# A change to a kernel

A Trainium2 kernel in raw Bass. Each change is traced through the code before it is run; then its result is given, and at the end why.

## The inputs

The reference program's inputs, by name, type and shape:

~~~text
x: float32 [4, 64, 64, 128]
L0_conv_cv1_w: float32 [64, 64]
L0_conv_cv1_g: float32 [64]
L0_conv_cv1_b: float32 [64]
L0_conv_in_proj_w: float32 [256, 64]
L0_conv_dw_w: float32 [3, 3, 1, 128]
L0_conv_dw_b: float32 [128]
L0_conv_x_proj_w: float32 [4, 36, 128]
L0_conv_dt_w: float32 [4, 128, 4]
L0_conv_dt_b: float32 [4, 128]
L0_conv_A_logs: float32 [512, 16]
L0_conv_Ds: float32 [512]
L0_conv_ln_g: float32 [128]
L0_conv_ln_b: float32 [128]
L0_conv_out_proj_w: float32 [64, 128]
L0_conv_cv2_w: float32 [64, 64]
L0_conv_cv2_g: float32 [64]
L0_conv_cv2_b: float32 [64]
L0_conv_bn0_g: float32 [64]
L0_conv_bn0_b: float32 [64]
L0_conv_c1_w: float32 [3, 3, 64, 64]
L0_conv_c1_b: float32 [64]
L0_conv_bn1_g: float32 [64]
L0_conv_bn1_b: float32 [64]
L0_conv_c2_w: float32 [3, 3, 64, 64]
L0_conv_c2_b: float32 [64]
L0_conv_bn2_g: float32 [64]
L0_conv_bn2_b: float32 [64]
L0_conv_c3_w: float32 [64, 64]
L0_conv_c3_b: float32 [64]
L0_conv_cv_w: float32 [64, 64]
L0_conv_cv_g: float32 [64]
L0_conv_cv_b: float32 [64]
L0_conv_cv3_w: float32 [128, 128]
L0_conv_cv3_g: float32 [128]
L0_conv_cv3_b: float32 [128]
L1_attn_w_attn: float32 [128, 384]
L1_attn_w_proj: float32 [128, 128]
L1_ffn_router_w: float32 [128, 8]
L1_ffn_router_b: float32 [8]
L1_ffn_expert_w: float32 [8, 128, 128]
L1_ffn_expert_b: float32 [8, 128]
~~~

## The kernel

This version passes the check below. Parts that the changes do not touch are left out, as marked.

~~~python
import numpy as np
from contextlib import ExitStack
import concourse.bass as bass
from concourse import mybir
F32 = mybir.dt.float32
BF16 = mybir.dt.bfloat16
ALU = mybir.AluOpType
ACT = mybir.ActivationFunctionType
AX = mybir.AxisListType
ds = bass.ds
P = 128
IMAGES, SIDE, CH = 4, 64, 128
HALF = CH // 2
TOK = SIDE * SIDE
BANK = 512
# ... lines 16 to 18 left out
TILES = TOK // P
# ... lines 20 to 25 left out
HEADS, HEAD = 8, 16
EXPERTS = 8
# ... lines 28 to 30 left out
        for name, width in widths:
# ... lines 32 to 34 left out
        at, width = self.at[name]
# ... lines 36 to 61 left out
def prepare(nc, weights, constants, constants16, w, c, c16, d, bias16):
    with ExitStack() as ctx:
        sb = lambda name, shape, dt=F32: ctx.enter_context(nc.sbuf_tensor(name, shape, dt))
        sem = lambda name: ctx.enter_context(nc.semaphore(name))
# ... lines 66 to 119 left out
def worked_out(engine, value):
    return value if isinstance(value, int) else engine.to_reg(value)
def conv_front(nc, x, w, c, d, scan_in, gate, left):
    with ExitStack() as ctx:
        sb = lambda name, shape: ctx.enter_context(nc.sbuf_tensor("cf_" + name, shape, F32))
        pb = lambda name: ctx.enter_context(nc.psum_tensor("cf_" + name, [P, BANK], F32))
        sem = lambda name: ctx.enter_context(nc.semaphore("cf_" + name))
# ... lines 127 to 142 left out
        c3_done, c3_relu, turned = sem("c3_done"), sem("c3_relu"), sem("turned")
# ... lines 144 to 277 left out
def state_scan(nc, w, c, c16, d, scan_in, scan_out):
    with ExitStack() as ctx:
        sb = lambda name, shape, dt=F32: ctx.enter_context(nc.sbuf_tensor("ss_" + name, shape, dt))
        pb = lambda name: ctx.enter_context(nc.psum_tensor("ss_" + name, [P, STEP], F32))
        sem = lambda name: ctx.enter_context(nc.semaphore("ss_" + name))
# ... lines 283 to 299 left out
        scanned, carried, c_done, multiplied, summed, y_done = (sem(n) for n in ("scanned", "carried", "c_done", "multiplied", "summed", "y_done"))
# ... lines 301 to 321 left out
        def _(pe):
            ident = CONSTANTS.of(c, "ident")
            select = CONSTANTS16.of(c16, "select", 96)
            def prep_dt(q):
# ... lines 326 to 328 left out
                for i in range(STEP // BANK):
                    last = nc.tensor.matmul(ps_prep[:, i * BANK:(i + 1) * BANK], slot_dt,
                                            x_in[:, ds(half(q) + i * BANK, BANK)], start=True, stop=True)
                last.then_inc(dt_done, 1)
            def prep_bc(q):
                pe.wait_ge(dt_read, q + 1)
                for i in range(STEP // BANK):
                    last = nc.tensor.matmul(ps_prep[0:96, i * BANK:(i + 1) * BANK], slot_bc,
                                            x_in[:, ds(half(q) + i * BANK, BANK)], start=True, stop=True)
                last.then_inc(bc_done, 1)
            def spread(out, n, q):
                for i in range(STEP // BANK):
                    last = nc.tensor.matmul(out[:, i * BANK:(i + 1) * BANK], select[:, n * P:(n + 1) * P],
# ... lines 342 to 351 left out
            with pe.Fori(0, ALL_CHUNKS) as j:
                m0 = j * STATES
                for n in range(STATES):
# ... lines 355 to 359 left out
                    for i in range(STEP // BANK):
                        last = nc.tensor.matmul(ps_y[:, i * BANK:(i + 1) * BANK], ident,
# ... lines 362 to 374 left out
        def _(act):
# ... lines 376 to 441 left out
        def _(pool):
# ... lines 443 to 465 left out
        def _(dve):
# ... lines 467 to 541 left out
GROUPS = 2
GROUP_HEADS = HEADS // GROUPS
SLOT = P // GROUP_HEADS
BLOCK_TILES = BANK // P
def conv_back(nc, x, w, c, d, scan_out, gate, left, tokens, q_parts, k_parts, values):
    with ExitStack() as ctx:
        sb = lambda name, shape, dt=F32: ctx.enter_context(nc.sbuf_tensor("cb_" + name, shape, dt))
        pb = lambda name: ctx.enter_context(nc.psum_tensor("cb_" + name, [P, BANK], F32))
        sem = lambda name: ctx.enter_context(nc.semaphore("cb_" + name))
        y = [sb(f"y{k}", [P, TOK]) for k in range(DIRS)]
        x_tok, t_tok = sb("x_tok", [P, TILES, CH]), sb("t_tok", [P, TILES, CH])
        centre, square, normed, scaled = (sb(n, [P, 2, BANK]) for n in ("centre", "square", "normed", "scaled"))
# ... lines 554 to 561 left out
        v_sb = sb("v_sb", [P, 2, GROUPS, BLOCK_TILES, GROUP_HEADS, SLOT])
# ... lines 563 to 576 left out
        def _(sp):
# ... lines 578 to 585 left out
            with sp.Fori(0, IMAGES) as b:
# ... lines 587 to 600 left out
                for g in range(CHUNKS):
                    i = g % 2
                    for s, dram in ((0, q_parts), (1, k_parts)):
                        sp.wait_ge(lo_done, 2 * (first + g) + s + 1)
                        for part, tile in enumerate((hi, mid, lo)):
                            sp.dma_start(dram[b, part, :, cols(g)], tile[:, s, :]).then_inc(qk_stored[s], 16)
                    sp.wait_ge(v_copied, first + g + 1)
                    for r in range(GROUPS):
                        sp.dma_start(values[b, r, :, g * BLOCK_TILES:(g + 1) * BLOCK_TILES, :],
                                     v_sb[:, i, r].rearrange("p t h v -> p t (h v)")).then_inc(v_stored[i], 16)
# ... lines 611 to 613 left out
            for i in range(2):
                sp.wait_ge(qk_stored[i], 16 * PARTS * IMAGES * CHUNKS)
                sp.wait_ge(v_stored[i], 16 * GROUPS * IMAGES * CHUNKS // 2)
        @block.gpsimd
        def _(pool):
            nc.gpsimd.memset(v_sb[:, :, :, :, :, :], 0.0).then_inc(ready, 1)
            pool.wait_ge(ready, 1)
            nc.gpsimd.memset(v_sb[:, :, :, :, :, HEAD:HEAD + 1].rearrange("p a b t h v -> p (a b t h) v"), 1.0).then_inc(ready, 1)
            nc.gpsimd.memset(eps[:, :], LN_EPS_SCAN).then_inc(ready, 1)
            with pool.Fori(0, IMAGES) as b:
                first = b * CHUNKS
                for g in range(CHUNKS):
                    pool.wait_ge(scale_done, first + g + 1)
                    pool.wait_ge(gate_loaded[g % 2], (b * (CHUNKS // 2) + g // 2) * 16 + 16)
                    nc.gpsimd.tensor_tensor(y[2][:, cols(g)], scaled[:, g % 2, :], gate_in[:, g % 2, :], ALU.mult).then_inc(gated, 1)
# ... lines 629 to 635 left out
        def _(pe):
            ident, mean = CONSTANTS.of(c, "ident"), CONSTANTS.of(c, "mean")
            cv_out, cv3, qkv = DERIVED.of(d, "cv_out"), WEIGHTS.of(w, "cv3"), WEIGHTS.of(w, "qkv")
            with pe.Fori(0, IMAGES) as b:
                first = b * CHUNKS
                pe.wait_ge(added, (b + 1) * 3)
                pe.wait_ge(v_copied, first)
# ... lines 643 to 650 left out
                for g in range(CHUNKS + 2):
# ... lines 652 to 661 left out
                    if g > 1:
# ... lines 663 to 665 left out
                        for t in range(BLOCK_TILES):
                            last = nc.tensor.transpose(ps_tok[:, t * P:(t + 1) * P], o_ch[:, h % 2, t * P:(t + 1) * P], ident)
                        last.then_inc(tok_done, 1)
                for g in range(CHUNKS + 1):
                    if g < CHUNKS:
                        pe.wait_ge(xn_done, first + g + 1)
                        pe.wait_ge(xn_copied, first + g)
                        for t in range(BLOCK_TILES):
                            last = nc.tensor.transpose(ps_xn[:, t * P:(t + 1) * P], xn_tok[:, g % 2, t * P:(t + 1) * P], ident)
                        last.then_inc(xn_turned, 1)
                    if g:
# ... lines 677 to 681 left out
                        pe.wait_ge(v_copied, first + h)
                        for t in range(BLOCK_TILES):
                            last = nc.tensor.matmul(ps_v[:, t * P:(t + 1) * P], xn_ch[:, h % 2, t * P:(t + 1) * P],
                                                    qkv[:, 2 * P:3 * P], start=True, stop=True)
                        last.then_inc(v_done, 1)
        @block.scalar
        def _(act):
            act.wait_ge(ready, 3)
            with act.Fori(0, IMAGES) as b:
                first = b * CHUNKS
                for g in range(CHUNKS + 1):
# ... lines 693 to 696 left out
                    if g:
# ... lines 698 to 706 left out
                        nc.scalar.activation(scaled[:, h % 2, :], normed[:, h % 2, :], ACT.Identity, bias=WEIGHTS.of(w, "ln_b"),
# ... lines 708 to 720 left out
                act.wait_ge(moments_done, (b + 1) * TILES)
# ... lines 722 to 726 left out
                for g in range(CHUNKS):
# ... lines 728 to 740 left out
                    act.wait_ge(v_stored[g % 2], (b * (CHUNKS // 2) + g // 2) * 16 * GROUPS)
                    for r in range(GROUPS):
                        last = nc.scalar.activation(
                            v_sb[:, g % 2, r, :, :, 0:HEAD],
                            ps_v[:, :].rearrange("p (t r h v) -> p r t h v", r=GROUPS, h=GROUP_HEADS, v=HEAD)[:, r], ACT.Copy)
                    last.then_inc(v_copied, 1)
        @block.vector
        def _(dve):
            dve.wait_ge(ready, 3)
            with dve.Fori(0, IMAGES) as b:
# ... lines 751 to 757 left out
                for g in range(CHUNKS + 1):
# ... lines 759 to 763 left out
                    if g:
# ... lines 765 to 767 left out
                        nc.vector.tensor_tensor(normed[:, h % 2, :], centre[:, h % 2, :], rstd[:, :], ALU.mult).then_inc(norm_done, 1)
# ... lines 769 to 771 left out
                for g in range(CHUNKS):
                    tiles = slice(g * BLOCK_TILES, (g + 1) * BLOCK_TILES)
                    dve.wait_ge(tok_done, first + g + 1)
                    nc.vector.tensor_tensor(t_tok[:, tiles, :], x_tok[:, tiles, :], ps_tok[:, :].rearrange("p (t c) -> p t c", c=CH),
# ... lines 776 to 780 left out
                    stats_done_due = worked_out(dve, b * TILES + (g + 1) * BLOCK_TILES)
# ... lines 782 to 785 left out
                dve.wait_ge(moments_done, (b + 1) * TILES)
                dve.wait_ge(t_rstd_done, b + 1)
                for g in range(CHUNKS + 1):
                    if g < CHUNKS:
                        dve.wait_ge(xn_turned, first + max(g - 1, 0))
                        for t in range(BLOCK_TILES):
                            n = g * BLOCK_TILES + t
                            last = nc.vector.tensor_scalar(xn_tok[:, g % 2, t * P:(t + 1) * P], t_tok[:, n, :], moments[:, n, 0:1],
                                                           t_rstd[:, n:n + 1], ALU.subtract, ALU.mult)
                        last.then_inc(xn_done, 1)
                    if g:
                        h = g - 1
                        for s in range(2):
                            n = 2 * (first + h) + s
                            dve.wait_ge(hi_done, n + 1)
                            dve.wait_ge(lo_done, n - 1 if h or s else 2 * first)
                            nc.vector.scalar_tensor_tensor(out=rest[:, s, :], in0=ps_qk[s][:, :], scalar=HEAD_SCALE if s == 0 else 1.0,
                                                           in1=hi[:, s, :], op0=ALU.mult, op1=ALU.subtract).then_inc(rest_done, 1)
Q_PARTS, K_PARTS = (0, 0, 1, 0, 1, 2), (0, 1, 0, 2, 1, 0)
SCORE_ROWS = HEAD * len(Q_PARTS)
# ... lines 806 to 823 stand in the diff
        o_sb, inverse, o_out = sb("o_sb", [P, BANK]), sb("inverse", [P, BANK]), sb("o_out", [P, BANK])
# ... lines 825 to 1118 stand in the diff
    with ExitStack() as ctx:
        sb = lambda name, shape, dt=F32: ctx.enter_context(nc.sbuf_tensor("ex_" + name, shape, dt))
        pb = lambda name, n=BANK: ctx.enter_context(nc.psum_tensor("ex_" + name, [P, n], F32))
        sem = lambda name: ctx.enter_context(nc.semaphore("ex_" + name))
        att, tok = sb("att", [P, 2, GROUPS, BANK]), sb("tok", [P, 2, BANK])
        t_sb, xn_tok, xn_ch = sb("t_sb", [P, 2, BANK]), sb("xn_tok", [P, BANK]), sb("xn_ch", [P, 2, BANK])
        stats, moments = sb("stats", [P, BLOCK_TILES, 6]), sb("moments", [P, BLOCK_TILES, 2])
        log_var, rstd, eps = sb("log_var", [P, BLOCK_TILES]), sb("rstd", [P, BLOCK_TILES]), sb("eps", [P, 1])
        tile_by = lambda name, n, dt=F32: sb(name, [P, BLOCK_TILES, n], dt)
        logits, best, index = tile_by("logits", EXPERTS), tile_by("best", 8), tile_by("index", 8, mybir.dt.uint32)
        index_f, order = tile_by("index_f", 8), sb("order", [P, EXPERTS])
        order_i = sb("order_i", [P, EXPERTS], mybir.dt.int32)
        is_first, is_second, first_w, second_w = (tile_by(n, EXPERTS) for n in ("is_first", "is_second", "first_w", "second_w"))
        gap, ratio, total, share1, share2 = (sb(n, [P, BLOCK_TILES]) for n in ("gap", "ratio", "total", "share1", "share2"))
        mix = sb("mix", [P, 2, BLOCK_TILES, EXPERTS])
        product = sb("product", [P, 2, EXPERTS * CH])
        half, quarter = sb("half", [P, 2, EXPERTS * CH // 2]), sb("quarter", [P, 2, EXPERTS * CH // 4])
        mixed, out_sb = sb("mixed", [P, 2, BANK]), sb("out_sb", [P, 2, BANK])
# ... lines 1137 to 1147 left out
        tile_cols = lambda t: slice(t * P, (t + 1) * P)
        @block.sync
        def _(sp):
            def load(n, source, i):
                for r in range(GROUPS):
                    sp.dma_start(att[:, i, r, :], attended[r, source]).then_inc(att_loaded, 16)
                sp.dma_start(tok[:, i, :], tokens[source]).then_inc(tok_loaded, 16)
            load(0, 0, 0)
            with sp.Fori(0, ALL_BLOCKS // 2) as k:
                for i in range(2):
                    n = k * 2 + i
                    sp.wait_ge(att_loaded, n * (16 * GROUPS) + 16 * GROUPS)
# ... lines 1160 to 1166 left out
            sp.wait_ge(att_loaded, 16 * GROUPS * (ALL_BLOCKS + 1))
            sp.wait_ge(tok_loaded, 16 * (ALL_BLOCKS + 1))
        @block.tensor
        def _(pe):
            ident, w_proj = CONSTANTS.of(c, "ident"), WEIGHTS.of(w, "w_proj")
            router, expert_w, ones16 = WEIGHTS.of(w, "router"), WEIGHTS.of(w, "experts"), CONSTANTS16.of(c16, "ones")
            def project(n, i):
                pe.wait_ge(att_loaded, n * (16 * GROUPS) + 16 * GROUPS)
                pe.wait_ge(added, n)
                for t in range(BLOCK_TILES):
                    for r in range(GROUPS):
                        last = nc.tensor.matmul(ps_proj[:, tile_cols(t)], att[:, i, r, tile_cols(t)], w_proj[:, r * P:(r + 1) * P],
                                                start=(r == 0), stop=(r == GROUPS - 1))
                last.then_inc(projected, 1)
            def turn(n, i):
                pe.wait_ge(xn_done, n + 1)
                pe.wait_ge(xn_copied, n)
                for t in range(BLOCK_TILES):
                    last = nc.tensor.transpose(ps_xn[:, tile_cols(t)], xn_tok[:, tile_cols(t)], ident)
                last.then_inc(xn_turned, 1)
            def route(n, i):
                pe.wait_ge(xn_copied, n + 1)
                pe.wait_ge(logits_done, n)
                for t in range(BLOCK_TILES):
                    last = nc.tensor.matmul(ps_router[:, t * EXPERTS:(t + 1) * EXPERTS], xn_ch[:, i, tile_cols(t)], router,
                                            start=True, stop=True)
                last.then_inc(routed, 1)
            def expert_products(n, i, t):
                pe.wait_ge(product_done, n * BLOCK_TILES + max(t - 1, 0))
                for e in range(2):
                    columns = slice(e * BANK, (e + 1) * BANK)
                    nc.tensor.matmul(ps_e[t % 2][:, columns], xn_ch[:, i, tile_cols(t)], expert_w[:, columns], start=True, stop=False)
                    last = nc.tensor.matmul(ps_e[t % 2][:, columns], ones16, bias16[:, columns], start=False, stop=True)
                last.then_inc(expert_done, 1)
# ... lines 1201 to 1204 left out
            with pe.Fori(0, ALL_BLOCKS // 2) as k:
# ... lines 1206 to 1215 left out
        def _(act):
            def front(n, i):
# ... lines 1218 to 1224 left out
                if not (isinstance(n, int) and n == 0):
# ... lines 1226 to 1231 left out
            with act.Fori(0, ALL_BLOCKS // 2) as k:
# ... lines 1233 to 1235 left out
        def _(pool):
            nc.gpsimd.memset(eps[:, :], LN_EPS).then_inc(ready, 1)
            nc.gpsimd.iota(order_i[:, :], pattern=[[1, EXPERTS]], base=0, channel_multiplier=0).then_inc(ready, 1)
            with pool.Fori(0, ALL_BLOCKS // 2) as k:
                for i in range(2):
                    n = k * 2 + i
                    for t in range(BLOCK_TILES):
# ... lines 1243 to 1246 left out
                        nc.gpsimd.tensor_tensor(half[:, s, :], product[:, s, 0:w2], product[:, s, w2:2 * w2], ALU.add).then_inc(halved, 1)
                        pool.wait_ge(halved, m + 1)
                        pool.wait_ge(tile_mixed, n * BLOCK_TILES + max(t - 1, 0))
                        nc.gpsimd.tensor_tensor(quarter[:, s, :], half[:, s, 0:w4], half[:, s, w4:2 * w4], ALU.add).then_inc(quartered, 1)
# ... lines 1251 to 1254 left out
        def _(dve):
            spread = lambda v: v.unsqueeze(2).to_broadcast([P, BLOCK_TILES, EXPERTS])
            def norm(n, i):
                dve.wait_ge(projected, n + 1)
                dve.wait_ge(tok_loaded, n * 16 + 16)
                if not (isinstance(n, int) and n == 0):
# ... lines 1261 to 1266 left out
                stats_done_due = worked_out(dve, n * BLOCK_TILES + BLOCK_TILES)
                xn_done_due = worked_out(dve, n)
# ... lines 1269 to 1273 left out
            def normalise(n, i):
# ... lines 1275 to 1277 left out
                for t in range(BLOCK_TILES):
                    last = nc.vector.tensor_scalar(xn_tok[:, tile_cols(t)], t_sb[:, i, tile_cols(t)], moments[:, t, 0:1], rstd[:, t:t + 1],
                                                   ALU.subtract, ALU.mult)
                last.then_inc(xn_done, 1)
            def choose(n, i):
# ... lines 1283 to 1286 left out
                logits_done_due = worked_out(dve, n + 1)
                gap_done_due = worked_out(dve, n)
# ... lines 1289 to 1293 left out
                best_done_due = worked_out(dve, n * BLOCK_TILES + BLOCK_TILES)
                small_due = worked_out(dve, n * SMALL)
# ... lines 1296 to 1298 left out
                for t in range(BLOCK_TILES):
                    nc.vector.max_index(index[:, t, :], best[:, t, :], logits[:, t, :]).then_inc(index_done, 1)
# ... lines 1301 to 1303 left out
                nc.vector.tensor_copy(index_f[:, :, :], index[:, :, :]).then_inc(small, 1)
# ... lines 1305 to 1309 left out
            def shares(n, i):
# ... lines 1311 to 1315 left out
                nc.vector.tensor_tensor(share2[:, :], ratio[:, :], share1[:, :], ALU.mult).then_inc(small, 1)
                nc.vector.tensor_tensor(first_w[:, :, :], is_first[:, :, :], spread(share1[:, :]), ALU.mult).then_inc(small, 1)
                dve.wait_ge(small, n * SMALL + SMALL)
                nc.vector.tensor_tensor(second_w[:, :, :], is_second[:, :, :], spread(share2[:, :]), ALU.mult).then_inc(second_done, 1)
# ... lines 1320 to 1323 left out
            def weigh(n, i, t):
                m = n * BLOCK_TILES + t
                dve.wait_ge(expert_done, m + 1)
                dve.wait_ge(mix_done, n + 1)
                dve.wait_ge(halved, n * BLOCK_TILES + max(t - 1, 0))
                nc.vector.tensor_tensor(product[:, t % 2, :].rearrange("p (e c) -> p e c", c=CH),
                                        ps_e[t % 2][:, :].rearrange("p (e c) -> p e c", c=CH),
                                        mix[:, i, t, :].unsqueeze(2).to_broadcast([P, EXPERTS, CH]), ALU.mult).then_inc(product_done, 1)
# ... lines 1332 to 1352 left out
def build(nc, x, weights, constants, constants16, out):
    dram = lambda name, shape, dt=F32: nc.dram_tensor(name, shape, dt).ap()
# ... lines 1355 to 1360 left out
    values = dram("values", (IMAGES, GROUPS, P, TILES, P))
# ... lines 1362 to 1366 left out
        sb = lambda name, shape, dt=F32: ctx.enter_context(nc.sbuf_tensor(name, shape, dt))
# ... lines 1368 to 1445 left out
~~~

## The check

Each version is built for the chip and then run in the instruction-level simulator with its race detector on. The run must end, and the outputs must be finite and agree with the reference within bounds. A version can fail by a data race, a semaphore race, a deadlock, NaN or inf, wrong values, a read of memory that it has not written, or a refusal by the build. The simulator fills memory that was never written with NaN and refuses most reads of bytes that still belong to an earlier tile.

## Change 1, to the kernel above

~~~diff
--- before.py
+++ after.py
@@ -806,18 +806,35 @@
 ROWS_MAX = SCORE_ROWS + PARTS
 UNITS = IMAGES * GROUPS
 QBLOCKS = TOK // BANK
+BLOCK_STEPS = [BLOCK_TILES * (i + 1) for i in range(QBLOCKS)]
 STEPS = [BLOCK_TILES * i * (i + 1) // 2 for i in range(QBLOCKS + 1)]
 TOP = GROUP_HEADS * BLOCK_TILES
 Q_SLOTS = 4
+AHEAD = 3
+TARGETS = [(j + AHEAD) % QBLOCKS for j in range(QBLOCKS)]
+ITEMS = [(j, kk, n) for j in TARGETS for kk in range(j + 1) for n in range(TOP)]
+OWN_ITEMS = sum(TOP * (j + 1) for j in range(AHEAD, QBLOCKS))
+OWN_STEPS = STEPS[QBLOCKS - 1] - 6
+NEXT_START = STEPS[QBLOCKS - 1] + 6
+NEXT_STEPS = STEPS[QBLOCKS] - 2 - NEXT_START
+K_CHUNKS = [(0, 1), (1, 2), (2, 3), (3, QBLOCKS)]
+def items_until(x):
+    own = min(OWN_ITEMS, OWN_ITEMS * x // OWN_STEPS)
+    after = max(0, x - NEXT_START)
+    return own + min(len(ITEMS) - OWN_ITEMS, (len(ITEMS) - OWN_ITEMS) * after // NEXT_STEPS)
+def items_of(x):
+    return [(m, *ITEMS[m]) for m in range(items_until(x), items_until(x + 1))]
+def completed(x):
+    return [(k, j) for k, j in enumerate(TARGETS)
+            if x >= 0 and items_until(x) < sum(TOP * (t + 1) for t in TARGETS[:k + 1]) <= items_until(x + 1)]
 def attention(nc, c, c16, q_parts, k_parts, values, maxima, attended):
     with ExitStack() as ctx:
         sb = lambda name, shape, dt=F32: ctx.enter_context(nc.sbuf_tensor("at_" + name, shape, dt))
         pb = lambda name, n=BANK: ctx.enter_context(nc.psum_tensor("at_" + name, [P, n], F32))
         sem = lambda name: ctx.enter_context(nc.semaphore("at_" + name))
-        k_sb = sb("k_sb", [ROWS_MAX, 2 * GROUP_HEADS * TOK], BF16)
+        k_sb = sb("k_sb", [ROWS_MAX, GROUP_HEADS, TOK], BF16)
         q_sb = sb("q_sb", [ROWS_MAX, Q_SLOTS, GROUP_HEADS, BANK], BF16)
-        v_sb = sb("v_sb", [P, 2 * TILES * P])
-        v_now = sb("v_now", [P, BLOCK_TILES, P])
+        v_sb = sb("v_sb", [P, TILES, P])
         weights = sb("weights", [P, 2, 2, 2, BANK])
         top, neg = sb("top", [P, TOP, QBLOCKS]), sb("neg", [P, TOP])
         m_rest, m_row = sb("m_rest", [TOP, P]), sb("m_row", [TOP, PARTS, P], BF16)
@@ -825,294 +842,268 @@
         ps_s = [pb(f"ps_s{i}", 2 * BANK) for i in range(2)]
         ps_m = [pb(f"ps_m{i}") for i in range(2)]
         ps_o, ps_x = pb("ps_o"), pb("ps_x")
-        names = ("ones k_loaded q_loaded v_loaded v_copied scored weighed summed max_scored maxed negated turned "
+        names = ("ones k_loaded q_loaded v_loaded scored weighed summed max_scored maxed negated turned "
                  "m_hi_done m_rest_done m_mid_done m_lo_done m_stored m_loaded o_copied sums_done inverted scaled o_stored").split()
-        (ones, k_loaded, q_loaded, v_loaded, v_copied, scored, weighed, summed, max_scored, maxed, negated, turned,
+        (ones, k_loaded, q_loaded, v_loaded, scored, weighed, summed, max_scored, maxed, negated, turned,
          m_hi_done, m_rest_done, m_mid_done, m_lo_done, m_stored, m_loaded, o_copied, sums_done, inverted, scaled, o_stored) = map(sem, names)
         block = ctx.enter_context(nc.Block())
-        def step(u, i, kk, t):
-            return u * STEPS[-1] + (STEPS[i] + t) + kk * BLOCK_TILES
-        def chunk(u, i, kk, n):
-            return u * (TOP * QBLOCKS * (QBLOCKS + 1) // 2) + (TOP * i * (i + 1) // 2 + n) + kk * TOP
+        PROLOGUE = TOP * AHEAD * (AHEAD + 1) // 2
+        PROLOGUE_ITEMS = [(m, j, kk, n) for m, (j, kk, n) in
+                          enumerate((j, kk, n) for j in range(AHEAD) for kk in range(j + 1) for n in range(TOP))]
+        Q_COUNT, K_COUNT = 16 * len(Q_PARTS), 16 * len(K_PARTS)
         def at_least(engine, semaphore, value):
             if not isinstance(value, int) or value > 0:
                 engine.wait_ge(semaphore, value)
+        def step(u, x):
+            return u * STEPS[-1] + x
         def block_of(u, i):
             return u * QBLOCKS + i
-        def following(u, i):
-            return (u, i + 1) if i + 1 < QBLOCKS else (u + 1, 0)
-        def first_pass(i):
-            reg, diag = [(i, n) for n in range(TOP)] if i + 1 < QBLOCKS else [], [(None, n) for n in range(TOP)]
-            todo = reg + diag
-            shares = [len(todo) * f // 16 for f in (7, 13, 16, 16)]
-            return [todo[a:b] for a, b in zip([0] + shares, shares)]
-        EVEN = [[(None, n) for n in range(TOP * t // BLOCK_TILES, TOP * (t + 1) // BLOCK_TILES)] for t in range(BLOCK_TILES)]
+        def item(u, m):
+            return u * len(ITEMS) + (PROLOGUE + m)
+        def target(u, k):
+            return u * QBLOCKS + (AHEAD + k)
         @block.sync
         def _(sp):
-            def load_k(u, v):
-                half = (v % 2) * (GROUP_HEADS * TOK)
+            def load_k(u, first, end):
                 source = k_parts.rearrange("b s (r h d) t -> b r s d h t", r=GROUPS, h=GROUP_HEADS)[u // GROUPS, u % GROUPS]
                 for g, part in enumerate(K_PARTS):
-                    sp.dma_start(k_sb[g * HEAD:(g + 1) * HEAD, ds(half, GROUP_HEADS * TOK)].rearrange("d (h t) -> d h t", t=TOK),
-                                 source[part]).then_inc(k_loaded, 16)
-                sp.dma_start(v_sb[:, ds((v % 2) * (TILES * P), TILES * P)],
-                             values.rearrange("b r p t v -> b r p (t v)")[u // GROUPS, u % GROUPS]).then_inc(v_loaded, 16)
+                    sp.dma_start(k_sb[g * HEAD:(g + 1) * HEAD, :, first * BANK:end * BANK],
+                                 source[part, :, :, first * BANK:end * BANK]).then_inc(k_loaded, 16)
+                tiles = slice(first * BLOCK_TILES, end * BLOCK_TILES)
+                sp.dma_start(v_sb[:, tiles, :], values[u // GROUPS, u % GROUPS, :, tiles, :]).then_inc(v_loaded, 16)
             def load_q(u, i):
                 source = q_parts.rearrange("b s (r h d) t -> b r s d h t", r=GROUPS, h=GROUP_HEADS)[u // GROUPS, u % GROUPS]
                 for g, part in enumerate(Q_PARTS):
                     sp.dma_start(q_sb[g * HEAD:(g + 1) * HEAD, i % Q_SLOTS], source[part, :, :, i * BANK:(i + 1) * BANK]).then_inc(q_loaded, 16)
-            def move_maxima(u, i):
-                sp.wait_ge(m_lo_done, block_of(u, i) + 1)
+            def move_maxima(number, i):
+                at_least(sp, m_loaded, number * 16)
+                sp.wait_ge(m_lo_done, number + 1)
                 sp.dma_start(maxima, m_row[:, :, :]).then_inc(m_stored, 16)
-                sp.wait_ge(m_stored, block_of(u, i) * 16 + 16)
+                sp.wait_ge(m_stored, number * 16 + 16)
                 sp.dma_start(q_sb[SCORE_ROWS:ROWS_MAX, i % Q_SLOTS].rearrange("s h (t q) -> s (h t) q", q=P),
                              maxima.rearrange("n s q -> s n q")).then_inc(m_loaded, 16)
-            load_q(0, 0)
-            load_k(0, 0)
-            sp.wait_ge(q_loaded, 16 * len(Q_PARTS))
-            load_q(0, 1)
-            move_maxima(0, 0)
+            for i in range(AHEAD):
+                at_least(sp, q_loaded, i * Q_COUNT)
+                load_q(0, i)
+                at_least(sp, k_loaded, i * K_COUNT)
+                at_least(sp, v_loaded, i * 16)
+                load_k(0, *K_CHUNKS[i])
+            for i in range(AHEAD):
+                move_maxima(i, i)
             with sp.Fori(0, UNITS) as u:
+                nc.cur_bb.disable_value_cache()
                 for i in range(QBLOCKS):
                     n = block_of(u, i)
-                    q_loaded_due, summed_due = worked_out(sp, (n + 2) * (16 * len(Q_PARTS))), worked_out(sp, step(u, i, 0, 0))
+                    q_loaded_due, summed_due = worked_out(sp, (n + AHEAD) * Q_COUNT), worked_out(sp, step(u, STEPS[i]))
                     sp.wait_ge(v_loaded, 16)
                     sp.wait_ge(q_loaded, q_loaded_due)
-                    at_least(sp, summed, summed_due)
-                    ahead = (u, i + 2) if i + 2 < QBLOCKS else ((u + 1) % UNITS, i + 2 - QBLOCKS)
-                    load_q(*ahead)
-                    if i == 1:
-                        sp.wait_ge(k_loaded, (u + 1) * (16 * len(K_PARTS)))
-                        sp.wait_ge(v_loaded, u * 16 + 16)
-                        load_k((u + 1) % UNITS, u + 1)
-                    v, j = following(u, i)
-                    move_maxima(v, j)
+                    sp.wait_ge(summed, summed_due)
+                    load_q((u + (i + AHEAD) // QBLOCKS) % UNITS if i + AHEAD >= QBLOCKS else u, (i + AHEAD) % QBLOCKS)
+                    if i == 0:
+                        sp.wait_ge(k_loaded, (u * len(K_CHUNKS) + 3) * K_COUNT)
+                        sp.wait_ge(v_loaded, (u * len(K_CHUNKS) + 3) * 16)
+                        load_k(u, *K_CHUNKS[3])
+                    moves = [(k, j) for x in range(STEPS[i], STEPS[i + 1]) for k, j in completed(x - 2)]
+                    for g in range(3):
+                        if i == QBLOCKS - 1:
+                            sp.wait_ge(k_loaded, (u * len(K_CHUNKS) + (4 + g)) * K_COUNT)
+                            sp.wait_ge(v_loaded, (u * len(K_CHUNKS) + (4 + g)) * 16)
+                            sp.wait_ge(summed, step(u, STEPS[i] + K_CHUNKS[g][1] * BLOCK_TILES))
+                            load_k((u + 1) % UNITS, *K_CHUNKS[g])
+                            for k, j in moves:
+                                if g and j == g - 1:
+                                    move_maxima(target(u, k), j)
+                    for k, j in moves:
+                        if i < QBLOCKS - 1 or j not in (0, 1):
+                            move_maxima(target(u, k), j)
                     sp.wait_ge(scaled, n + 1)
                     sp.dma_start(attended[u % GROUPS, (u // GROUPS) * QBLOCKS + i], o_out[:, :]).then_inc(o_stored, 16)
             sp.wait_ge(o_stored, 16 * UNITS * QBLOCKS)
-            sp.wait_ge(m_loaded, 16 * (UNITS * QBLOCKS + 1))
-            sp.wait_ge(q_loaded, 16 * len(Q_PARTS) * (UNITS * QBLOCKS + 2))
-            sp.wait_ge(k_loaded, 16 * len(K_PARTS) * (UNITS + 1))
-            sp.wait_ge(v_loaded, 16 * (UNITS + 1))
+            sp.wait_ge(m_loaded, 16 * (UNITS * QBLOCKS + AHEAD))
+            sp.wait_ge(q_loaded, Q_COUNT * (UNITS * QBLOCKS + AHEAD))
+            sp.wait_ge(k_loaded, K_COUNT * (UNITS * len(K_CHUNKS) + 3))
+            sp.wait_ge(v_loaded, 16 * (UNITS * len(K_CHUNKS) + 3))
         @block.tensor
         def _(pe):
             ident, head_sum = CONSTANTS.of(c, "ident"), CONSTANTS.of(c, "head_sum")
             ident16, above, below = (CONSTANTS16.of(c16, n) for n in ("ident", "above", "below"))
-            def max_scores(u, i, kk, n):
+            def max_scores(number, m, i, kk, n):
                 h, t = n // BLOCK_TILES, n % BLOCK_TILES
-                diag = kk is None
-                kk = i if diag else kk
-                m = chunk(u, i, kk, n)
+                diag = kk == i
                 width = (t + 1) * P if diag else BANK
-                at_least(pe, maxed, m - 1)
-                out = ps_m[n % 2]
+                at_least(pe, maxed, number - 1)
+                out = ps_m[m % 2]
                 last = nc.tensor.matmul(out[:, 0:width], q_sb[0:SCORE_ROWS, i % Q_SLOTS, h, t * P:(t + 1) * P],
-                                        k_sb[0:SCORE_ROWS, ds((u % 2) * (GROUP_HEADS * TOK) + h * TOK + kk * BANK, width)],
-                                        start=True, stop=not diag)
+                                        k_sb[0:SCORE_ROWS, h, kk * BANK:kk * BANK + width], start=True, stop=not diag)
                 if diag:
                     last = nc.tensor.matmul(out[:, width - P:width], ident16, below, start=False, stop=True)
                 last.then_inc(max_scored, 1)
-            def scores(u, i, kk, t, diag):
-                s = step(u, i, kk, t)
-                off = t * P if diag else 0
-                for p in range(2):
-                    if isinstance(kk, int) and kk == 0 and t == 0:
-                        at_least(pe, weighed, s * 2)
-                    else:
-                        pe.wait_ge(weighed, s * 2 - 1 + p)
-                    for h in (2 * p, 2 * p + 1):
-                        out = ps_s[p][:, (h % 2) * BANK + off:(h % 2 + 1) * BANK]
-                        last = nc.tensor.matmul(out, k_sb[:, ds((u % 2) * (GROUP_HEADS * TOK) + h * TOK + kk * BANK + t * P, P)],
-                                                q_sb[:, i % Q_SLOTS, h, off:BANK], start=True, stop=not diag)
-                        if diag:
-                            last = nc.tensor.matmul(out[:, 0:P], ident16, above, start=False, stop=True)
-                    last.then_inc(scored, 1)
-            def weighted_sum(u, i, kk, t, diag):
-                s = step(u, i, kk, t)
-                off = t * P if diag else 0
-                pe.wait_ge(weighed, s * 2 + 2)
-                pe.wait_ge(v_copied, s + 1)
-                begin = isinstance(kk, int) and kk == 0 and t == 0
-                if begin:
+            def unit_max_scores(u, items):
+                for m, j, kk, n in items:
+                    if kk == 0 and n == 0:
+                        pe.wait_ge(q_loaded, (target(u, TARGETS.index(j)) + 1) * Q_COUNT)
+                        if j < AHEAD:
+                            pe.wait_ge(k_loaded, (u * len(K_CHUNKS) + (5 + j)) * K_COUNT)
+                        if j == AHEAD:
+                            pe.wait_ge(k_loaded, (u * len(K_CHUNKS) + 4) * K_COUNT)
+                    max_scores(item(u, m), m, j, kk, n)
+            def scores(u, i, y, p):
+                diag, off = y >= i * BLOCK_TILES, max(0, y - i * BLOCK_TILES) * P
+                pe.wait_ge(weighed, (step(u, STEPS[i] + y) * 2) - 1 + p) if (i or y) else at_least(pe, weighed, step(u, 0) * 2)
+                for h in (2 * p, 2 * p + 1):
+                    out = ps_s[p][:, (h % 2) * BANK + off:(h % 2 + 1) * BANK]
+                    last = nc.tensor.matmul(out, k_sb[:, h, y * P:(y + 1) * P], q_sb[:, i % Q_SLOTS, h, off:BANK], start=True, stop=not diag)
+                    if diag:
+                        last = nc.tensor.matmul(out[:, 0:P], ident16, above, start=False, stop=True)
+                last.then_inc(scored, 1)
+            def weighted_sum(u, i, y):
+                off = max(0, y - i * BLOCK_TILES) * P
+                end = y + 1 == BLOCK_STEPS[i]
+                if end:
+                    pe.wait_ge(weighed, step(u, STEPS[i] + y) * 2 + 2)
+                if y == 0:
                     at_least(pe, o_copied, block_of(u, i))
                 for h in range(GROUP_HEADS):
-                    last = nc.tensor.matmul(ps_o[h * SLOT:(h + 1) * SLOT, off:BANK], v_now[:, t, h * SLOT:(h + 1) * SLOT],
-                                            weights[:, t % 2, h // 2, h % 2, off:BANK], start=begin, stop=(diag and t == BLOCK_TILES - 1),
-                                            skip_group_check=True)
+                    last = nc.tensor.matmul(ps_o[h * SLOT:(h + 1) * SLOT, off:BANK], v_sb[:, y, h * SLOT:(h + 1) * SLOT],
+                                            weights[:, y % 2, h // 2, h % 2, off:BANK], start=(y == 0), stop=end, skip_group_check=True)
                 last.then_inc(summed, 1)
-            def turn_maxima(u, i):
-                n = block_of(u, i)
-                pe.wait_ge(negated, n + 1)
-                if not (isinstance(n, int) and n == 0):
-                    pe.wait_ge(inverted, n - 1)
+            def turn_maxima(number, blocks_done):
+                pe.wait_ge(negated, number + 1)
+                at_least(pe, m_rest_done, number)
+                at_least(pe, inverted, blocks_done)
                 nc.tensor.transpose(ps_x[0:TOP, 0:P], neg[:, :], ident).then_inc(turned, 1)
             def head_sums(u, i):
                 n = block_of(u, i)
                 pe.wait_ge(o_copied, n + 1)
-                pe.wait_ge(m_rest_done, n + 2)
+                x = STEPS[i + 1]
+                turns = sum(len(completed(z)) for z in range(x - 1))
+                pe.wait_ge(m_rest_done, target(u, turns))
+                at_least(pe, inverted, n)
                 nc.tensor.matmul(ps_x[:, :], head_sum, o_sb[:, :], start=True, stop=True).then_inc(sums_done, 1)
-            pe.wait_ge(q_loaded, 16 * len(Q_PARTS))
-            pe.wait_ge(k_loaded, 16 * len(K_PARTS))
-            pe.wait_ge(ones, 2)
-            for n in range(TOP):
-                max_scores(0, 0, None, n)
-            turn_maxima(0, 0)
+            pe.wait_ge(ones, 1)
+            for m, j, kk, n in PROLOGUE_ITEMS:
+                if kk == 0 and n == 0:
+                    pe.wait_ge(q_loaded, (j + 1) * Q_COUNT)
+                    pe.wait_ge(k_loaded, (j + 1) * K_COUNT)
+                max_scores(m, m, j, kk, n)
+                if kk == j and n == TOP - 1:
+                    turn_maxima(j, 0)
             with pe.Fori(0, UNITS) as u:
+                nc.cur_bb.disable_value_cache()
                 for i in range(QBLOCKS):
-                    v, j = following(u, i)
-                    nc.cur_bb.disable_value_cache()
                     pe.wait_ge(m_loaded, block_of(u, i) * 16 + 16)
-                    pe.wait_ge(q_loaded, (block_of(v, j) + 1) * (16 * len(Q_PARTS)))
-                    pe.wait_ge(v_loaded, u * 16 + 16)
-                    if j == 0:
-                        pe.wait_ge(k_loaded, (u + 2) * (16 * len(K_PARTS)))
-                    def group(kk, then):
-                        for t in range(BLOCK_TILES):
-                            share = EVEN[t] if j else []
-                            for _, n in share[0:2]:
-                                max_scores(v, j, kk, n)
-                            if t + 1 < BLOCK_TILES:
-                                scores(u, i, kk, t + 1, False)
-                            else:
-                                scores(u, i, kk + 1, 0, then)
-                            for _, n in share[2:3]:
-                                max_scores(v, j, kk, n)
-                            weighted_sum(u, i, kk, t, False)
-                            for _, n in share[3:4]:
-                                max_scores(v, j, kk, n)
-                    scores(u, i, 0, 0, i == 0)
-                    if i > 1:
-                        group(0, False)
-                        if i > 2:
-                            with pe.Fori(1, i - 1) as kk:
-                                nc.cur_bb.disable_value_cache()
-                                group(kk, False)
-                            nc.cur_bb.disable_value_cache()
-                    if i:
-                        group(i - 1, True)
-                    for t, share in enumerate(first_pass(i)):
-                        half = len(share) // 2
-                        for kk, n in share[:half]:
-                            max_scores(v, j, kk, n)
-                        if t + 1 < BLOCK_TILES:
-                            scores(u, i, i, t + 1, True)
-                        for kk, n in share[half:]:
-                            max_scores(v, j, kk, n)
-                        if t + 1 == BLOCK_TILES:
-                            turn_maxima(v, j)
-                        weighted_sum(u, i, i, t, True)
+                    if i in (0, AHEAD):
+                        pe.wait_ge(v_loaded, (u * len(K_CHUNKS) + (3 if i == 0 else 4)) * 16)
+                    for p in range(2):
+                        scores(u, i, 0, p)
+                    for y in range(BLOCK_STEPS[i]):
+                        x = STEPS[i] + y
+                        items = items_of(x)
+                        cut = [len(items) * q // 4 for q in range(5)]
+                        unit_max_scores(u, items[:cut[1]])
+                        for k, _ in completed(x - 1):
+                            turn_maxima(target(u, k), block_of(u, i))
+                        if y + 1 < BLOCK_STEPS[i]:
+                            scores(u, i, y + 1, 0)
+                            unit_max_scores(u, items[cut[1]:cut[2]])
+                            scores(u, i, y + 1, 1)
+                        else:
+                            unit_max_scores(u, items[cut[1]:cut[2]])
+                        unit_max_scores(u, items[cut[2]:cut[3]])
+                        weighted_sum(u, i, y)
+                        unit_max_scores(u, items[cut[3]:])
                     head_sums(u, i)
         @block.scalar
         def _(act):
-            def weigh(u, i, kk, t, diag):
-                s = step(u, i, kk, t)
-                off = t * P if diag else 0
-                if i == 0:
-                    at_least(act, summed, step(u, i, 0, 0) if t == 0 else s - 1)
+            def weigh(u, i, y):
+                s = step(u, STEPS[i] + y)
+                off = max(0, y - i * BLOCK_TILES) * P
+                if STEPS[i] + y >= 2:
+                    act.wait_ge(summed, s - 1)
                 else:
-                    act.wait_ge(summed, s - 1)
+                    act.wait_ge(summed, step(u, 0))
                 for p in range(2):
                     act.wait_ge(scored, s * 2 + p + 1)
-                    nc.scalar.activation(weights[:, t % 2, p, :, off:BANK], ps_s[p][:, :].rearrange("p (h q) -> p h q", q=BANK)[:, :, off:BANK],
+                    nc.scalar.activation(weights[:, y % 2, p, :, off:BANK], ps_s[p][:, :].rearrange("p (h q) -> p h q", q=BANK)[:, :, off:BANK],
                                          ACT.Exp).then_inc(weighed, 1)
-            def split_maxima(u, i):
-                n = block_of(u, i)
-                act.wait_ge(turned, n + 1)
-                at_least(act, m_stored, n * 16)
+            def first_part(number):
+                act.wait_ge(turned, number + 1)
+                at_least(act, m_stored, number * 16)
                 nc.scalar.activation(m_row[:, 0, :], ps_x[0:TOP, 0:P], ACT.Copy).then_inc(m_hi_done, 1)
-                act.wait_ge(m_rest_done, n + 1)
+            def second_part(number):
+                act.wait_ge(m_rest_done, number + 1)
                 nc.scalar.activation(m_row[:, 1, :], m_rest[:, :], ACT.Copy).then_inc(m_mid_done, 1)
-            split_maxima(0, 0)
+            for k in range(AHEAD):
+                first_part(k)
+                second_part(k)
             with act.Fori(0, UNITS) as u:
+                nc.cur_bb.disable_value_cache()
                 for i in range(QBLOCKS):
-                    if i > 2:
-                        with act.Fori(0, i) as kk:
-                            for t in range(BLOCK_TILES):
-                                weigh(u, i, kk, t, False)
-                    else:
-                        for kk in range(i):
-                            for t in range(BLOCK_TILES):
-                                weigh(u, i, kk, t, False)
-                    for t in range(BLOCK_TILES):
-                        weigh(u, i, i, t, True)
-                    split_maxima(*following(u, i))
-                    act.wait_ge(summed, step(u, i, i, BLOCK_TILES))
+                    for y in range(BLOCK_STEPS[i]):
+                        x = STEPS[i] + y
+                        weigh(u, i, y)
+                        for k, _ in completed(x - 2):
+                            second_part(target(u, k))
+                        for k, _ in completed(x - 1):
+                            first_part(target(u, k))
+                    act.wait_ge(summed, step(u, STEPS[i + 1]))
                     at_least(act, scaled, block_of(u, i))
                     act.wait_ge(sums_done, block_of(u, i))
                     nc.scalar.activation(o_sb[:, :], ps_o[:, :], ACT.Copy).then_inc(o_copied, 1)
         @block.gpsimd
         def _(pool):
-            half = GROUP_HEADS * TOK
-            nc.gpsimd.memset(k_sb[SCORE_ROWS:ROWS_MAX, 0:half], 1.0).then_inc(ones, 1)
-            pool.wait_ge(ones, 1)
-            nc.gpsimd.memset(k_sb[SCORE_ROWS:ROWS_MAX, half:2 * half], 1.0).then_inc(ones, 1)
-            pool.wait_ge(ones, 2)
-            def copy_v(u, i, kk, t):
-                s = step(u, i, kk, t)
-                summed_due = worked_out(pool, step(u, i, 0, 0) if i == 0 else s - 3)
-                pool.wait_ge(ones, 2)
-                at_least(pool, summed, summed_due)
-                nc.gpsimd.tensor_copy(v_now[:, t, :], v_sb[:, ds((u % 2) * (TILES * P) + (kk * BLOCK_TILES + t) * P, P)]).then_inc(v_copied, 1)
-            with pool.Fori(0, UNITS) as u:
-                pool.wait_ge(v_loaded, u * 16 + 16)
-                for i in range(QBLOCKS):
-                    if i > 2:
-                        with pool.Fori(0, i + 1) as kk:
-                            for t in range(BLOCK_TILES):
-                                copy_v(u, i, kk, t)
-                    else:
-                        for kk in range(i + 1):
-                            for t in range(BLOCK_TILES):
-                                copy_v(u, i, kk, t)
-                    pool.wait_ge(inverted, block_of(u, i) + 1)
-                    at_least(pool, o_stored, block_of(u, i) * 16)
-                    nc.gpsimd.tensor_tensor(o_out[:, :], o_sb[:, :], inverse[:, :], ALU.mult).then_inc(scaled, 1)
+            nc.gpsimd.memset(k_sb[SCORE_ROWS:ROWS_MAX, :, :], 1.0).then_inc(ones, 1)
+            with pool.Fori(0, UNITS * QBLOCKS) as n:
+                pool.wait_ge(inverted, n + 1)
+                pool.wait_ge(o_stored, n * 16)
+                nc.gpsimd.tensor_tensor(o_out[:, :], o_sb[:, :], inverse[:, :], ALU.mult).then_inc(scaled, 1)
         @block.vector
         def _(dve):
-            def maximum(u, i, kk, n):
+            def maximum(number, m, i, kk, n):
                 t = n % BLOCK_TILES
-                width = (t + 1) * P if kk is None else BANK
-                kk = i if kk is None else kk
-                dve.wait_ge(max_scored, chunk(u, i, kk, n) + 1)
-                nc.vector.reduce_max(top[:, n, ds(kk, 1)], ps_m[n % 2][:, 0:width], AX.X).then_inc(maxed, 1)
-            def negate_maxima(u, i):
-                n = block_of(u, i)
-                dve.wait_ge(maxed, chunk(u, i, i, TOP))
-                at_least(dve, turned, n)
+                width = (t + 1) * P if kk == i else BANK
+                dve.wait_ge(max_scored, number + 1)
+                nc.vector.reduce_max(top[:, n, kk:kk + 1], ps_m[m % 2][:, 0:width], AX.X).then_inc(maxed, 1)
+            def negate_maxima(count, number, i):
+                dve.wait_ge(maxed, count)
+                at_least(dve, turned, number)
                 nc.vector.tensor_reduce(neg[:, :], top[:, :, 0:i + 1], AX.X, ALU.max, negate=True).then_inc(negated, 1)
-            def split_maxima(u, i):
-                n = block_of(u, i)
-                dve.wait_ge(m_hi_done, n + 1)
-                at_least(dve, m_lo_done, n)
+            def after_first_part(number):
+                dve.wait_ge(m_hi_done, number + 1)
+                at_least(dve, m_lo_done, number)
                 nc.vector.tensor_tensor(m_rest[:, :], ps_x[0:TOP, 0:P], m_row[:, 0, :], ALU.subtract).then_inc(m_rest_done, 1)
-                dve.wait_ge(m_mid_done, n + 1)
+            def third_part(number):
+                dve.wait_ge(m_mid_done, number + 1)
                 nc.vector.tensor_tensor(m_row[:, 2, :], m_rest[:, :], m_row[:, 1, :], ALU.subtract).then_inc(m_lo_done, 1)
-            for n in range(TOP):
-                maximum(0, 0, None, n)
-            negate_maxima(0, 0)
-            split_maxima(0, 0)
+            def unit_maxima(u, items):
+                for m, j, kk, n in items:
+                    if kk == 0 and n == 0:
+                        dve.wait_ge(negated, target(u, TARGETS.index(j)))
+                    maximum(item(u, m), m, j, kk, n)
+            for m, j, kk, n in PROLOGUE_ITEMS:
+                if kk == 0 and n == 0:
+                    at_least(dve, negated, j)
+                maximum(m, m, j, kk, n)
+                if kk == j and n == TOP - 1:
+                    negate_maxima(m + 1, j, j)
+                    after_first_part(j)
+                    third_part(j)
             with dve.Fori(0, UNITS) as u:
+                nc.cur_bb.disable_value_cache()
                 for i in range(QBLOCKS):
-                    v, j = following(u, i)
-                    dve.wait_ge(m_hi_done, 1)
-                    dve.wait_ge(negated, block_of(v, j))
-                    if j:
-                        if i > 1:
-                            with dve.Fori(0, i) as kk:
-                                for n in range(TOP):
-                                    maximum(v, j, kk, n)
-                        else:
-                            for kk in range(i):
-                                for n in range(TOP):
-                                    maximum(v, j, kk, n)
-                        for n in range(TOP):
-                            maximum(v, j, i, n)
-                    for n in range(TOP):
-                        maximum(v, j, None, n)
-                    negate_maxima(v, j)
-                    split_maxima(v, j)
+                    for y in range(BLOCK_STEPS[i]):
+                        x = STEPS[i] + y
+                        items = items_of(x)
+                        unit_maxima(u, items[:len(items) // 2])
+                        for k, _ in completed(x - 1):
+                            after_first_part(target(u, k))
+                        for k, _ in completed(x - 2):
+                            third_part(target(u, k))
+                        unit_maxima(u, items[len(items) // 2:])
+                        for k, j in completed(x):
+                            negate_maxima(item(u, items_until(x + 1)), target(u, k), j)
                     dve.wait_ge(sums_done, block_of(u, i) + 1)
-                    at_least(dve, scaled, block_of(u, i))
+                    dve.wait_ge(scaled, block_of(u, i))
                     nc.vector.reciprocal(inverse[:, :], ps_x[:, :]).then_inc(inverted, 1)
 ALL_BLOCKS = IMAGES * CHUNKS
 def experts(nc, w, c, c16, bias16, attended, tokens, out):
~~~

### Trace

1. Hunks, in the diff's order.
 - Constants: BLOCK_STEPS, AHEAD = 3, TARGETS, ITEMS, OWN_ITEMS, OWN_STEPS, NEXT_START, NEXT_STEPS, K_CHUNKS, and the helpers `items_until`, `items_of`, `completed`.
 - Buffers: `k_sb` and `v_sb` become single-copy; `v_now` and semaphore `v_copied` go. PSUM names are unchanged: `ps_s` 4 banks, `ps_m` 2, `ps_o` 1, `ps_x` 1.
 - Index helpers: `item` and `target` replace `chunk`, `following`, `first_pass`.
 - sync: K and V arrive in four chunks, Q three blocks ahead; `move_maxima` follows `completed`.
 - tensor: max-score items are spread over all steps; `weighed` waits split by half; `ps_x` guarded by `m_rest_done` and `inverted`.
 - scalar: `split_maxima` becomes `first_part` and `second_part`.
 - gpsimd: V copying goes; one loop scales `o_out`.
 - vector: maxima by item, with `negated`, `m_rest_done`, `m_lo_done` placed by step.

2. Numbers. QBLOCKS = 8, BLOCK_TILES = 4, TOP = 16, UNITS = 8. STEPS = 0, 4, 12, 24, 40, 60, 84, 112, 144. TARGETS = 3, 4, 5, 6, 7, 0, 1, 2. Item counts are 64, 80, 96, 112, 128, 16, 32, 48, so OWN_ITEMS = 480 and there are 576 items. OWN_STEPS = 106, NEXT_START = 118, NEXT_STEPS = 24. PROLOGUE = 16·3·4/2 = 96. `k_sb` shrinks from 64 to 32 KiB per partition, so space is no question.

3. Prologue. Can it stall? PE waits for Q and K chunk j, runs items 0 to 95 with `at_least(pe, maxed, number - 1)`, and turns after each target's last item. The vector code calls `negate_maxima(m + 1, j, j)` right after that item, before target j + 1, so `negated` is 1, 2, 3 and `at_least(dve, negated, j)` is met each time. ACT's parts run in the same order, and SP's `move_maxima(i, i)` waits `m_lo_done` i + 1. The prologue leaves `negated` = 3, `maxed` = 96, `m_loaded` = 48.

4. Score and sum handoff without `v_copied`. Is `weighted_sum` ordered after both exps of its step? For a non-final y, `scores(u, i, y + 1, 1)` comes first on PE and waits `weighed` at 2(s+1) − 1 + 1 = 2s + 2, which is both halves. A final y has its own `pe.wait_ge(weighed, ... * 2 + 2)`. The weights slot y % 2 is rewritten after `summed` s − 1, meaning steps through s − 2; every block has an even number of steps, so parity carries over block edges. Closed by those waits.

5. V and K loads. At unit 0, PE waits `v_loaded` 48 at i = 0 and 64 at i = 3, but block 3's chunk starts at tile 12, which is K_CHUNKS[3]; blocks 0 to 2 use tiles 0 to 11. K chunk 3 is awaited at 4·K_COUNT by the first item of target 3. SP issues that load at i = 0 after waiting for the first three. No unloaded read in the first blocks.

6. `ps_x`. Its writers are `turn_maxima` and `head_sums`, both on PE. The turn waits `m_rest_done` number and `inverted` blocks_done; `head_sums` waits `m_rest_done` target(u, turns) and `inverted` n. For block 0, turns = 0, giving 3, which the prologue supplies. DVE reads only after ACT's `m_hi_done`, so the two readers of this bank do not overlap, as a bank shared by two engines requires by the Trainium skill's PSUM page.

7. First trips of the unit loop, u = 0. `items_of(0)` covers m = 0 to 3 (480//106 = 4). The first item is (3, 0, 0), and DVE executes `dve.wait_ge(negated, target(u, TARGETS.index(j)))`, which is 0·8 + 3 + 0 = 3. The prologue supplied 3, so steps 0 to 13 go on. `completed` is empty there, since 480·14//106 = 63 is below 64.

8. Step x = 14, in block 2 (steps 12 to 23), where target 3 finishes. `items_until(14)` = 6720//106 = 63 and `items_until(15)` = 7200//106 = 67. `items_of(14)` is therefore m = 63, 64, 65, 66. Item 63 is (3, 3, 15), the last of target 3. Item 64 is (4, 0, 0), the first of target 4. Does the new target's wait find target 3's negation already issued?

9. DVE's order within the step is `unit_maxima(u, items[:len(items) // 2])`, that is 63 and 64; then `after_first_part` and `third_part` for earlier completions; then 65 and 66; and last `for k, j in completed(x): negate_maxima(...)`. At item 64, kk == 0 and n == 0, so DVE waits `negated` ≥ target(0, TARGETS.index(4)) = 0 + 3 + 1 = 4. The value is 3.

10. Who can raise it? The only increment of `negated` is in `negate_maxima`, called on the vector queue alone. `completed(14)` holds (0, 3), because 63 < 64 ≤ 67, so that fourth increment is issued later in this same step, behind the wait. The vector stream waits on its own later instruction. The mismatch does not depend on timing: the streams are fixed, and no other engine touches `negated`.

11. Effect elsewhere. PE issues items 63 to 65: item 65 has number 161 and waits `maxed` 160, which item 63's reduce supplies. Item 66 (number 162) waits `maxed` 161, which only item 64's reduce gives. PE halts at step 14; ACT then lacks scores; SP stays at `scaled`. Nothing ends.

12. Could another fault come earlier, in steps 0 to 13? `ps_m[m % 2]` keeps its parity since 96 and 576 are even, and reuse waits `maxed` number − 1. At i = 1, SP reloads Q slot 0 after `summed` 4, by which time block 0's scores are used. `o_sb` is rewritten after `scaled` and `sums_done`; `o_out` after `o_stored`; `inverse` after `scaled`. Matmul widths stay at or below 512, and gpsimd touches only SBUF. Nothing printed fails there or looks refused by the build.

13. Weighing. The riskiest waits elsewhere (split `weighed` waits, `ps_x` sharing, chunked loads) hold through the early steps. The self-wait on `negated` at unit 0, step 14 is certain on every schedule and met first, so a deadlock is the forecast, whichever stage reports it.

Verdict before the run: it deadlocks (chance of passing: 3 in 100).

### Result

The version deadlocked.

~~~text
DeadlockException: Deadlock detected!
simulate(): machine quiescent with 7 timeline(s) still parked — deadlock:
  Core 0: DVE waits for an instruction of its own.
  The program has branches, so an instruction said to be still to come may never run.
  Core 0: DVE is stuck at I-24523 (FusedRegOps, just before kernel.py:1066): at_negated (Sem206) is 3 and must be >= 4. DVE I-18523 (TensorReduce, kernel.py:1070) would add 1, but comes 8 instructions after this wait, on the same engine; 7 more instructions would add to it.
  Core 0: ACT is stuck at I-24028 (FusedRegOps, just before kernel.py:1032): at_turned (Sem207) is 3 and must be >= 4. PE I-7213 (Matmult, kernel.py:974) would add 1, but comes 6 instructions after I-7191, where PE is stuck; 7 more instructions would add to it.
  Core 0: SP is stuck at I-4654 (DMACopy, kernel.py:881): at_m_lo_done (Sem211) is 3 and must be >= 4. DVE I-18582 (TensorTensor, kernel.py:1077) would add 1, but comes 27 instructions after I-24523, where DVE is stuck; 7 more instructions would add to it.
  Core 0: PL is stuck at I-17853 (RegisterAlu, just before kernel.py:1059): at_inverted (Sem216) is 2 and must be >= 3. DVE I-18202 (Reciprocal, kernel.py:1107) adds 1 on each pass of its loop, and DVE is stuck in that loop at I-24523; 7 more instructions would add to it.
  Core 0: PE is stuck at I-7191 (Matmult, kernel.py:936): at_maxed (Sem205) is 160 and must be >= 161. DVE I-18091 (TensorReduce, kernel.py:1066) adds 1 on each pass of its loop, and DVE is stuck in that loop at I-24523; 575 more instructions would add to it.
~~~

## Trying a fix

Steps 9 and 10 found this: DVE's stuck wait just before line 1066, `at_negated` 3 of 4, precedes its own TensorReduce at line 1070. The repair must issue each negation between its target's last reduce and the next target's first, keeping the wait that protects `top`.

~~~diff
--- before.py
+++ after.py
@@ -1081,4 +1081,6 @@
                         dve.wait_ge(negated, target(u, TARGETS.index(j)))
                     maximum(item(u, m), m, j, kk, n)
+                    if kk == j and n == TOP - 1:
+                        negate_maxima(item(u, m + 1), target(u, TARGETS.index(j)), j)
             for m, j, kk, n in PROLOGUE_ITEMS:
                 if kk == 0 and n == 0:
@@ -1101,6 +1103,4 @@
                             third_part(target(u, k))
                         unit_maxima(u, items[len(items) // 2:])
-                        for k, j in completed(x):
-                            negate_maxima(item(u, items_until(x + 1)), target(u, k), j)
                     dve.wait_ge(sums_done, block_of(u, i) + 1)
                     dve.wait_ge(scaled, block_of(u, i))
~~~

Item 63 is now followed by the negation that raises `negated` to 4, before item 64 waits. `item(u, m + 1)` counts exactly the reduces issued so far. The earlier negation waits for the previous `turned`, which PE reaches one step after the previous target completes, well before this one. The main risk is a second fault in later blocks or at the unit change; recounted Q slots, K chunks and maxima moves show none. Chance of passing: 85 in 100.

The patched version passed the check.

The passing run confirms that the self-wait is gone and that no second fault showed in the later blocks or at the unit change; the patched version was not run on a chip. The patch cures the fault by issue order. It keeps the wait that guards `top` and the spread of items over steps, and gives up only the end-of-step place of the negation. Cutting `items_of` at target boundaries could also serve. Neither hunk was tested alone.

## Why change 1 failed

The deciding rule is that an in-order queue cannot pass a wait whose only increment stands behind it. It comes from the code, with the Trainium skill's PSUM page, which says that the VectorE queue is strict FIFO.

The replaced kernel called `negate_maxima(v, j)` after all of a block's maxima and before the next block's wait.

A chip would hang too (not run).

The trace in hindsight. The forecast was right, and so was its cause. Steps 8 to 10 decided it, and the patched version bears them out.

Step 11 is false twice. "ACT then lacks scores": step 15's scores were issued during step 14, and ACT parks on `turned`, 3 of 4. "SP stays at `scaled`": SP parks on `m_lo_done`, 3 of 4, since block 2's `move_maxima` precedes the `scaled` wait.

The PE count there, 160 against 161, is right. Step 10's "no other engine touches `negated`" is too broad: PE waits on it in `turn_maxima`, but only the vector queue raises it, which is what the argument needs. Step 1 is loose on the tensor hunk. Except at a block's first step, the removed `scores` already waited `weighed` at `s * 2 - 1 + p` for each half, so at all other steps what the change splits is the call. The items do not reach all steps either: `items_until` gives none to steps 106 to 117, 142 and 143. Neither point touches the cause. The failing run stopped at step 14 and settled nothing about later units; the patched version ran through all of them and passed.

To carry over. When work is cut into per-step batches, find a batch that straddles two targets. Where the increment that the second target's wait needs comes from the same in-order queue as the wait, check that it is issued before the wait.
